# A change to a kernel

A Trainium2 kernel in raw Bass. Each change is traced through the code before it is run; then its result is given, and at the end why.

## The inputs

From the reference program:

~~~python
kernel_name = 'mk_prb_d1_jaxref_r4_610d8c'
~~~

The reference program's inputs, by name, type and shape:

~~~text
L0_attn_x: float32 [1, 2048, 512]
L0_attn_Wq: float32 [512, 512]
L0_attn_Wkv: float32 [512, 256]
L0_attn_Wo: float32 [512, 512]
L0_attn_bo: float32 [512]
L0_ffn_gate_W_packed: int32 [4096, 256]
L0_ffn_gate_scales: float32 [4096, 16]
L0_ffn_up_W_packed: int32 [4096, 256]
L0_ffn_up_scales: float32 [4096, 16]
L0_ffn_down_W_packed: int32 [512, 2048]
L0_ffn_down_scales: float32 [512, 128]
~~~

## The kernel

This version passes the check below. Parts that the changes do not touch are left out, as marked.

~~~python
from contextlib import ExitStack
import numpy as np
import concourse.bass as bass
from concourse import mybir
F32 = mybir.dt.float32
F32R = mybir.dt.float32r
F16 = mybir.dt.float16
BF16 = mybir.dt.bfloat16
I32 = mybir.dt.int32
ALU = mybir.AluOpType
ACT = mybir.ActivationFunctionType
AX = mybir.AxisListType
RMAX = bass.bass_isa.ReduceOp.max
P = 128
T, C = 2048, 512
HEADS, KVH, HD = 16, 4, 32
# ... lines 17 to 20 left out
KT = C // P
CH = 512
NCH = T // CH
TPC = CH // P
# ... lines 25 to 27 left out
WORDS = GROUP * C // 2 // P
SB = WORDS * 2 // BLOCK
assert NG == HEADS
AUG = 8
NB = 2
XS = 2.0 ** 4
WS = 2.0 ** 8
NIB = 2.0 ** 14
IS = 2.0 ** -10
LIM = 2.0 ** 60
# ... lines 38 to 44 stand in the diff
    for c in range(NCH):
        d = TPC * c
        out += [(c, [(j, 0, 0)], CH) for j in range(d + 1)]
        out.append((c, [(d + 1, 0, P), (d + 3, 3 * P, 3 * P)], CH))
        out.append((c, [(d + 2, 0, 2 * P)], 2 * P))
    return out
BLOCKS = score_blocks()
NBLK = len(BLOCKS)
BLK_END = [sum(b[0] <= c for b in BLOCKS) for c in range(NCH)]
MAXP = [(c, i, m) for c in range(NCH) for i in range(TPC) for m in range(c + 1)]
NMAX = len(MAXP)
MAX_END = [sum(m[0] <= c for m in MAXP) for c in range(NCH)]
MAX_PER_SLOT = [2, 2, 2, 2, 2, 2] + [2, 1] * 4 + [2, 1] * 5 + [1]
# ... lines 58 to 63 stand in the diff
def ffn_pieces():
    out = []
    for w in range(NCH):
        for a in range(2):
            out += [("gate", w, a, 0), ("gate", w, a, 1), ("up", w, a, 0), ("up", w, a, 1)]
            if w:
                out += [("down", w - 1, 2 * a, 0), ("down", w - 1, 2 * a + 1, 0)]
    return out + [("down", NCH - 1, t, 0) for t in range(TPC)]
PIECES = ffn_pieces()
assert len(PIECES) == SLOTS
def build(nc, x, Wq, Wkv, Wo, bo, packed, scales, augq, augk, out):
    x_d = x.rearrange("b t c -> (b t) c")
    out_d = out.rearrange("b t c -> (b t) c")
    q_s = nc.dram_tensor("q_parts", [2, HEADS * HD, T], F32, kind="Internal").ap()
    k_s = nc.dram_tensor("k_parts", [2, KVH * HD, T], F32, kind="Internal").ap()
# ... lines 79 to 81 left out
    with ExitStack() as ctx:
        def sb(name, shape, dt, c=ctx):
            return c.enter_context(nc.sbuf_tensor(name, shape, dt))
        def bank(name, c=ctx):
            return c.enter_context(nc.psum_tensor(name, [P, CH], F32))
        def sem(name):
            return ctx.enter_context(nc.semaphore(name))
# ... lines 89 to 91 left out
        ident = sb("ident", [P, P], F32)
        identb = sb("identb", [P, P], BF16)
        mask_ts = sb("mask_ts", [P, P], BF16)
# ... lines 95 to 101 left out
def preamble(nc, e):
    (x_d, Wq, Wkv, scales, augq, augk, q_s, k_s, v_s, aug_s) = (
        e[n] for n in ("x_d", "Wq", "Wkv", "scales", "augq", "augk", "q_s", "k_s", "v_s", "aug_s"))
    xh, xl, acc, ident, identb, mask_ts, mask_st, sc, tab, oscale = (
        e[n] for n in ("xh", "xl", "acc", "ident", "identb", "mask_ts", "mask_st", "sc", "tab", "oscale"))
    with ExitStack() as ctx:
        def sb(name, shape, dt):
            return ctx.enter_context(nc.sbuf_tensor(name, shape, dt))
        def sem(name):
            return ctx.enter_context(nc.semaphore(name))
        xin = [sb(f"xin{i}", [P, TPC, C], F32) for i in range(2)]
# ... lines 113 to 118 left out
        vt = sb("vt", [P, TPC, KVH, 2, HD], F32R)
        augf = sb("augf", [P, T], F32)
        augr = sb("augr", [P, T], F32R)
        stats = sb("stats", [P, TPC, 6], F32)
        mv = sb("mv", [P, TPC, 2], F32)
        ve = sb("ve", [P, TPC], F32)
        sd = sb("sd", [P, TPC], F32)
        rs = sb("rs", [P, TPC], F32)
        nt_ = sb("nt_", [P, TPC], F32)
# ... lines 128 to 135 left out
        turn = [ctx.enter_context(nc.psum_tensor(f"turn{i}", [P, CH], F32)) for i in range(2)]
        proj = [ctx.enter_context(nc.psum_tensor(f"proj{i}", [P, CH], F32)) for i in range(2)]
        vps = ctx.enter_context(nc.psum_tensor("vps", [P, CH], F32))
# ... lines 139 to 166 left out
        with nc.Block() as block:
            @block.sync
            def _(sp):
# ... lines 170 to 186 left out
                for c in range(NCH):
                    cols = slice(c * CH, (c + 1) * CH)
                    if c + 2 < NCH:
                        load_x(c + 2)
                    for m in range(NPROJ):
                        n = NPROJ * c + m
                        dst = q_s if m < KVH else k_s
                        rows = slice(m * P, (m + 1) * P) if m < KVH else slice(0, P)
                        sp.wait_ge(part_lo, n + 1)
                        sp.dma_start(dst[0, rows, cols], ph[n % 2][:].bitcast(F32)).then_inc(q_out[n % 2], 16)
                        sp.dma_start(dst[1, rows, cols], pl[n % 2][:].bitcast(F32)).then_inc(q_out[n % 2], 16)
                    sp.wait_ge(v_lo, c + 1)
                    for g in range(KVH):
                        sp.dma_start(v_s[g, :, TPC * c:TPC * (c + 1), :],
# ... lines 201 to 206 left out
            def _(pool):
                nc.gpsimd.memset(ident[:], 0.0).then_inc(pool_step, 1)
                nc.gpsimd.memset(mask_ts[:], 0.0).then_inc(pool_step, 1)
# ... lines 210 to 218 left out
                nc.gpsimd.tensor_copy(identb[:], ident[:]).then_inc(ident_done, 1)
# ... lines 220 to 223 left out
            def _(pe):
                pe.wait_ge(ident_done, 1)
                for c in range(NCH):
# ... lines 227 to 230 left out
                    for k in range(KT):
# ... lines 232 to 235 left out
                        for j in range(TPC):
                            mm = nc.tensor.transpose(turn[n % 2][:, j * P:(j + 1) * P],
                                                     xin[c % 2][:, j, k * P:(k + 1) * P], ident[:])
                        mm.then_inc(turned, 1)
# ... lines 240 to 242 left out
                    for m in range(NPROJ):
# ... lines 244 to 246 left out
                        for k in range(KT):
# ... lines 248 to 251 left out
                            mm = nc.tensor.matmul(proj[n % 2][:], lhs, xt[c % 2][:, k, :],
                                                  start=(k == 0), stop=(k == KT - 1))
                        mm.then_inc(projected, 1)
                    if c >= 1:
                        pe.wait_ge(v_lo, c)
                    for j in range(TPC):
                        for k in range(KT):
                            mm = nc.tensor.matmul(vps[:, j * P:(j + 1) * P], xt[c % 2][:, k, j * P:(j + 1) * P],
                                                  wkv[:, k, KVH * HD:], start=(k == 0), stop=(k == KT - 1))
                    mm.then_inc(v_sum, 1)
            @block.scalar
            def _(act):
# ... lines 264 to 267 left out
                for c in range(NCH):
                    cols = slice(c * CH, (c + 1) * CH)
                    if c >= 2:
                        act.wait_ge(v_sum, c - 1)
                    for k in range(KT):
                        n = KT * c + k
                        act.wait_ge(turned, n + 1)
                        nc.scalar.activation(xt[c % 2][:, k, :], turn[n % 2][:], ACT.Copy).then_inc(xt_done, 1)
                        nc.scalar.activation(xh[:, k, cols], turn[n % 2][:], ACT.Copy, scale=XS).then_inc(xh_done, 1)
                    if c + 1 < NCH:
                        root(c + 1)
                    for m in range(NPROJ):
# ... lines 280 to 283 left out
                        nc.scalar.activation(ph[n % 2][:], proj[n % 2][:], ACT.Copy,
# ... lines 285 to 289 left out
                    nc.scalar.activation(vt[:, :, :, 0, :], vps[:].rearrange("p (j g d) -> p j g d", j=TPC, g=KVH),
                                         ACT.Copy).then_inc(v_hi, 1)
            @block.vector
            def _(dve):
# ... lines 294 to 298 left out
                def layer_norm(c):
                    xc = xin[c % 2]
                    dve.wait_ge(x_in[c % 2], 16 * (c // 2 + 1))
                    for j in range(TPC):
                        last = nc.vector.bn_stats(stats[:, j, :], xc[:, j, :])
                    link(last)
                    for j in range(TPC):
                        last = nc.vector.bn_aggr(mv[:, j, :], stats[:, j, :])
                    link(last)
                    if c:
                        dve.wait_ge(sqrt_done, c)
                    link(nc.vector.tensor_scalar(ve[:], mv[:, :, 1], EPS, None, ALU.add))
# ... lines 311 to 313 left out
                    link(nc.vector.tensor_tensor(nt_[:], rs[:], rs[:], ALU.mult))
                    link(nc.vector.tensor_tensor(nt_[:], nt_[:], ve[:], ALU.mult))
                    link(nc.vector.tensor_scalar(nt_[:], nt_[:], -0.5, 1.5, ALU.mult, ALU.add))
                    link(nc.vector.tensor_tensor(rs[:], rs[:], nt_[:], ALU.mult))
                    for j in range(TPC):
                        last = nc.vector.tensor_scalar(xc[:, j, :], xc[:, j, :], mv[:, j, 0:1], rs[:, j:j + 1],
                                                       ALU.subtract, ALU.mult)
                    last.then_inc(xn_done, 1)
                def powers(src, dst, idst, step):
                    link(nc.vector.tensor_reduce(dst, src, AX.X, ALU.max))
                    link(nc.vector.tensor_reduce(idst, src, AX.X, ALU.min))
                    link(nc.vector.scalar_tensor_tensor(dst, idst, -1.0, dst, ALU.mult, ALU.max))
                    link(nc.vector.tensor_scalar(dst, dst, 1 / LIM, LIM, ALU.max, ALU.min))
                    link(nc.vector.tensor_scalar(dst.bitcast(I32), dst.bitcast(I32), 0x7F800000, None, ALU.bitwise_and))
                    link(nc.vector.tensor_scalar(idst.bitcast(I32), dst.bitcast(I32), -1.0, float(254 << 23),
                                                 ALU.mult, ALU.add))
                def scale_tables():
                    dve.wait_ge(sc_in, 48)
                    for m in range(2):
                        src = sraw[m][:].rearrange("p (t b) -> p t b", b=C // BLOCK)
                        powers(src, big[m][:], inv[m][:], 0)
                        link(nc.vector.scalar_tensor_tensor(
                            sc[m][:].rearrange("p g (a b) -> p (g a) b", a=2), src, NIB * WS,
                            inv[m][:].unsqueeze(2).broadcast_to([P, 2 * NG, C // BLOCK]), ALU.mult, ALU.mult))
                    src = sraw[2][:].rearrange("p (k b) -> p k b", k=KT)
                    powers(src, big[2][:], inv[2][:], 0)
                    for k in range(KT):
                        link(nc.vector.tensor_scalar(
                            sc[2][:].rearrange("p g (k b) -> p k g b", k=KT)[:, k],
                            src[:, k, :].rearrange("p (g b) -> p g b", g=NG), inv[2][:, k:k + 1], NIB * WS,
                            ALU.mult, ALU.mult))
                    rows = big[0][:].rearrange("p (g a) -> p g a", a=2)
                    link(nc.vector.tensor_scalar(tab[:, :, 0:2], rows, float(np.sqrt(GELU_A)) / (XS * WS), None, ALU.mult))
                    link(nc.vector.tensor_scalar(tab[:, :, 2:4], rows, GELU_C / (XS * WS), None, ALU.mult))
                    link(nc.vector.tensor_tensor(rr[:], big[0][:], big[1][:], ALU.mult))
                    nc.vector.tensor_reduce(rmax[:], rr[:], AX.X, ALU.max).then_inc(rmax_done, 1)
                    dve.wait_ge(rall_done, 1)
                    link(nc.vector.tensor_scalar(rinv[:].bitcast(I32), rall[:].bitcast(I32), -1.0, float(254 << 23),
                                                 ALU.mult, ALU.add))
                    link(nc.vector.tensor_scalar(tab[:, :, 4:6], rr[:].rearrange("p (g a) -> p g a", a=2),
                                                 rinv[:, 0:1], None, ALU.mult))
                    link(nc.vector.tensor_scalar(oscale[:], big[2][:], rall[:, 0:1], 1 / (WS * IS), ALU.mult, ALU.mult))
# ... lines 356 to 363 left out
                for c in range(NCH):
                    cols = slice(c * CH, (c + 1) * CH)
                    for k in range(KT):
                        n = KT * c + k
                        dve.wait_ge(xh_done, n + 1)
                        nc.vector.scalar_tensor_tensor(xl[:, k, cols], turn[n % 2][:], XS, xh[:, k, cols],
                                                       ALU.mult, ALU.subtract).then_inc(xl_done, 1)
                    if c + 1 < NCH:
                        layer_norm(c + 1)
                    for m in range(NPROJ):
# ... lines 374 to 377 left out
                        nc.vector.scalar_tensor_tensor(
                            pl[n % 2][:], proj[n % 2][:],
                            float(np.float32(1 / np.sqrt(np.float32(HD)))) if m < KVH else 1.0,
                            ph[n % 2][:].bitcast(F32), ALU.mult, ALU.subtract).then_inc(part_lo, 1)
                    dve.wait_ge(v_hi, c + 1)
                    nc.vector.tensor_tensor(vt[:, :, :, 1, :], vps[:].rearrange("p (j g d) -> p j g d", j=TPC, g=KVH),
# ... lines 384 to 387 left out
def main_loop(nc, e):
    packed, augk = e["packed"], e["augk"]
    q_s, k_s, v_s, aug_s, o_s = (e[n] for n in ("q_s", "k_s", "v_s", "aug_s", "o_s"))
    xh, xl, acc, ident, identb, mask_ts, mask_st, sc, tab = (
        e[n] for n in ("xh", "xl", "acc", "ident", "identb", "mask_ts", "mask_st", "sc", "tab"))
    with ExitStack() as ctx:
        def sb(name, shape, dt):
            return ctx.enter_context(nc.sbuf_tensor(name, shape, dt))
        def bank(name):
            return ctx.enter_context(nc.psum_tensor(name, [P, CH], F32))
        def sem(name):
            return ctx.enter_context(nc.semaphore(name))
        raw = [sb(f"raw{m}", [P, WORDS], I32) for m in range(3)]
        dec = sb("dec", [P, 2, WORDS], I32)
        wf = sb("wf", [P, 2 * WORDS], F32)
        wh = [sb(f"wh{b}", [P, 3, 2, C], F16) for b in range(2)]
        wl = [sb(f"wl{b}", [P, 3, 2, C], F16) for b in range(2)]
        cur = [sb(f"cur{b}", [P, 6], F32) for b in range(2)]
# ... lines 406 to 409 left out
        qst = sb("qst", [P, NCH, CH], F32R)
# ... lines 411 to 414 left out
        phi = [sb(f"phi{i}", [P, CH], F32R) for i in range(PP)]
        plo = [sb(f"plo{i}", [P, CH], F32R) for i in range(PP)]
        mxp = [sb(f"mxp{i}", [P, TPC, NCH], F32) for i in range(2)]
        mxc = sb("mxc", [P, TPC], F32)
        nmx = sb("nmx", [P, TPC, NB], F32)
        bhi = sb("bhi", [NB, CH], F32R)
        keep = sb("keep", [NB, 1], F32)
        oraw = [sb(f"oraw{i}", [3 * HD, CH], F32) for i in range(2)]
# ... lines 423 to 428 stand in the diff
        const_in = sem("const_in")
        const_r = sem("const_r")
        keep_in = sem("keep_in")
        o_out = [sem(f"o_out{i}") for i in range(2)]
        gate_done = sem("gate_done")
        up_done = sem("up_done")
        down_done = sem("down_done")
        max_done = sem("max_done")
# ... lines 437 to 447 left out
        exp_done = sem("exp_done")
        phi_done = sem("phi_done")
        plo_done = sem("plo_done")
        bhi_done = sem("bhi_done")
        brow_done = sem("brow_done")
        oraw_done = sem("oraw_done")
        red_done = sem("red_done")
# ... lines 455 to 461 left out
        wl_done = sem("wl_done")
# ... lines 463 to 466 left out
        SEEDED = (gelu_done, prod_done, acc_done, red_done, brow_done, exp_done, oraw_done, plo_done, il_done,
                  pv_done, down_done, mxc_done, maxt_done, square_done, *o_out)
        def after(signals):
            return signals + 1
        def since(base, k, ring):
            return base + max(k - ring + 1, 0)
        GU = 2 * NCH
        ND = NCH * TPC
        def decode_step(dve, m, step, g, before, n_w):
            if step == 0:
                dve.wait_ge(raw_in[m], (before + 1) * 16)
# ... lines 478 to 482 left out
            if step == 2:
                dve.wait_ge(dec_step, before * 9 + m * 3 + 2)
                nc.vector.tensor_scalar(dec[:].rearrange("p a w -> p (a w)"), dec[:].rearrange("p a w -> p (a w)"),
                                        0x8E00, None, ALU.bitwise_and).then_inc(dec_step, 1)
            if step >= 3:
                b = step - 3
                if b == 0:
                    dve.wait_ge(dec_step, before * 9 + m * 3 + 3)
                    dve.wait_ge(wturn_done, before * 6 + 2 * m)
                codes = dec[:, b].bitcast(F16).rearrange("p (s j two) -> p s j two", j=BLOCK // 2, two=2)[:, :, :, 0]
                nc.vector.tensor_tensor(
# ... lines 494 to 517 stand in the diff
            def _(sp):
                def load_raw(m, g):
                    if m < 2:
                        src = packed[m].rearrange("(g a p) w -> g p a w", a=2, p=P)[bass.ds(g, 1)]
                        dst = raw[m][:].rearrange("p (a w) -> p a w", a=2)
                    else:
                        src = packed[2].rearrange("(k p) (g w) -> g p k w", p=P, w=GROUP // 2)[bass.ds(g, 1)]
                        dst = raw[m][:].rearrange("p (k w) -> p k w", k=KT)
                    sp.dma_start(dst, src.rearrange("o p a w -> (o p) a w")).then_inc(raw_in[m], 16)
                def load_kv(i, b):
                    g = i // REP
                    for part, at in ((0, HD), (0, 2 * HD), (1, 3 * HD)):
                        sp.dma_start(kst[b][at:at + HD, :].bitcast(F32), k_s[part, bass.ds(g * HD, HD), :]).then_inc(kv_in[b], 16)
                    sp.dma_start(vst[b][:, :, 0:2 * HD].bitcast(F32), v_s[bass.ds(g, 1)].rearrange("o p t d -> (o p) t d")
                                 ).then_inc(kv_in[b], 16)
                def load_q(i, c):
                    cols = slice(c * CH, (c + 1) * CH)
                    sp.dma_start(qst[0:AUG, c, :].bitcast(F32), aug_s[bass.ds(i * AUG, AUG), cols]).then_inc(q_in[c], 16)
                    for part, at in ((0, HD), (1, 2 * HD), (0, 3 * HD)):
                        sp.dma_start(qst[at:at + HD, c, :].bitcast(F32), q_s[part, bass.ds(i * HD, HD), cols]).then_inc(q_in[c], 16)
# ... lines 538 to 552 left out
                def body(i, par, pair):
                    nxt = (i + 1) % HEADS
                    sp.wait_ge(pv_done, after(i * NBLK))
                    load_kv(nxt, 1 - par)
                    for c in range(NCH):
                        sp.wait_ge(score_done, i * NBLK + BLK_END[c])
# ... lines 559 to 565 left out
                def store_o(i, c):
                    sp.wait_ge(oraw_done, after(i * NCH + c + 1))
# ... lines 568 to 576 left out
                for b in range(2):
                    sp.wait_ge(o_out[b], after(48 * HEADS * NCH // 2))
            @block.tensor
            def _(pe):
                for m in range(3):
                    for a in range(2):
                        turn_weights(pe, m, a, 0, None)
                def body(i, par, pair):
                    def mlp(s, half):
                        kind, w, a, part = PIECES[s]
                        if kind == "down":
                            n = w * TPC + a
                            dst = down_ps[n % 2]
                            for q in range(3 * half, 3 * half + 3):
                                if q == 0:
                                    pe.wait_ge(ih_done, i * GU + 2 * w + 2)
                                    pe.wait_ge(acc_done, after(since(i * ND, n, 2)))
                                b, term = q // 3, q % 3
                                if term == 2:
                                    pe.wait_ge(il_done, after(i * GU + 2 * w + b + 1))
                                lhs = (ih, ih, il)[term][w % 2][:, b, a * P:(a + 1) * P]
                                rhs = (wh, wl, wh)[term][par][:, 2, b, :]
                                mm = nc.tensor.matmul(dst[:], lhs, rhs, start=(q == 0), stop=(q == 5))
                            if half:
                                mm.then_inc(down_done, 1)
                            return
                        m = 0 if kind == "gate" else 1
                        dst = gate_ps if m == 0 else up_ps
                        n = 2 * w + a
                        for q in range(6 * part + 3 * half, 6 * part + 3 * half + 3):
                            if q == 0:
                                pe.wait_ge(gelu_done if m == 0 else prod_done, after(i * GU + n))
                            k, term = q // 3, q % 3
                            lhs = (wh, wl, wh)[term][par][:, m, a, k * P:(k + 1) * P]
                            rhs = (xh, xh, xl)[term][:, k, w * CH:(w + 1) * CH]
                            mm = nc.tensor.matmul(dst[:], lhs, rhs, start=(q == 0), stop=(q == 11))
                        if part and half:
                            mm.then_inc(gate_done if m == 0 else up_done, 1)
                    def maximum(n):
# ... lines 616 to 641 stand in the diff
                            diag = j >= TPC * c
                            mm = nc.tensor.matmul(score_ps[:, col:col + width], kst[par][:, j * P:(j + 1) * P],
                                                  qst[:, c, tok:CH], start=True, stop=True,
                                                  skip_group_check=True)
                            if diag:
                                mm = nc.tensor.matmul(score_ps[:, col:col + P], identb[:], mask_st[:], start=False,
                                                      stop=True, skip_group_check=True)
                        mm.then_inc(score_done, 1)
                    def values(n):
                        c, tiles, _ = BLOCKS[n]
                        if n == 0 or BLOCKS[n - 1][0] != c:
                            pe.wait_ge(oraw_done, after(i * NCH + c))
                        pe.wait_ge(phi_done, i * NBLK + n + 1)
                        pe.wait_ge(plo_done, after(i * NBLK + n + 1))
                        for src in (phi, plo):
                            for j, col, tok in tiles:
                                width = CH - tok
                                mm = nc.tensor.matmul(
                                    o_ps[0:3 * HD, tok:CH], vst[par][:, j, :], src[n % PP][:, col:col + width],
                                    start=(j == 0 and src is phi), stop=(n == BLK_END[c] - 1 and src is plo),
                                    skip_group_check=True)
                        mm.then_inc(pv_done, 1)
# ... lines 664 to 676 stand in the diff
                        if s in TURN_MAX_AT:
# ... lines 678 to 684 stand in the diff
                for m in range(3):
                    for a in range(2):
                        weights_hi(act, m, a, 0, 0)
                def body(i, par, pair):
                    def square(n):
                        a = n % 2
                        act.wait_ge(gate_done, i * GU + n + 1)
                        act.wait_ge(prod_done, after(since(i * GU, n, 2)))
                        nc.scalar.activation(gl[a][:], gate_ps[:], ACT.Square,
                                             scale=cur[par][:, a:a + 1]).then_inc(square_done, 1)
                    def tanh(n):
                        a = n % 2
                        act.wait_ge(inner_done, i * GU + n + 1)
                        nc.scalar.activation(gl[a][:], gl[a][:], ACT.Tanh,
                                             scale=cur[par][:, 2 + a:3 + a]).then_inc(tanh_done, 1)
                    def exp(n):
                        cols = BLOCKS[n][2]
                        act.wait_ge(score_done, i * NBLK + n + 1)
                        act.wait_ge(plo_done, after(since(i * NBLK, n, PR)))
                        nc.scalar.activation(p32[n % PR][:, 0:cols], score_ps[:, 0:cols], ACT.Exp).then_inc(exp_done, 1)
# ... lines 705 to 711 stand in the diff
                        nc.scalar.activation(oraw[c % 2][:], o_ps[0:3 * HD, :], ACT.Copy).then_inc(oraw_done, 1)
                    act.wait_ge(cur_done, i + 1)
                    for s in range(SLOTS + 2):
                        if s - 1 in TURN_MAX_AT:
# ... lines 716 to 723 stand in the diff
                            m, a = TURN_W_AT[s - 1]
# ... lines 725 to 733 stand in the diff
                for b in range(2):
                    nc.vector.memset(kst[b][0:HD, :].bitcast(F32), 0.0).then_inc(keep_in, 1)
                nc.vector.memset(qst[0:HD, :, :].bitcast(F32), 0.0).then_inc(keep_in, 1)
                dve.wait_ge(keep_in, 3)
                for c in range(NCH):
                    dve.wait_ge(const_in, 16 * (c + 1))
                    for b in range(2):
                        last = nc.vector.tensor_copy(kst[b][0:AUG, c * CH:(c + 1) * CH], p32[0][0:AUG, :])
                    last.then_inc(const_r, 1)
                nc.vector.memset(vst[0][:, :, 2 * HD:].bitcast(F32), 1.0).then_inc(const_r, 1)
                nc.vector.memset(vst[1][:, :, 2 * HD:].bitcast(F32), 1.0).then_inc(const_r, 1)
                nc.vector.tensor_scalar(keep[:], ident[0:NB, 1:2], -1.0, None, ALU.mult).then_inc(const_r, 1)
                nc.vector.tensor_copy(cur[0][:], tab[:, 0, :]).then_inc(cur_done, 1)
# ... lines 747 to 751 left out
                def body(i, par, pair):
                    nxt = (i + 1) % HEADS
                    def inner(n):
                        a = n % 2
                        dve.wait_ge(square_done, after(i * GU + n + 1))
                        nc.vector.scalar_tensor_tensor(gl[a][:], gl[a][:], 1.0, gate_ps[:], ALU.add, ALU.mult
                                                       ).then_inc(inner_done, 1)
                    def gelu(n):
                        a = n % 2
                        dve.wait_ge(tanh_done, i * GU + n + 1)
                        nc.vector.scalar_tensor_tensor(gl[a][:], gl[a][:], 1.0, gate_ps[:], ALU.add, ALU.mult
                                                       ).then_inc(gelu_done, 1)
                    def product(n):
                        a = n % 2
                        dve.wait_ge(up_done, i * GU + n + 1)
                        dve.wait_ge(gelu_done, after(i * GU + n + 1))
                        dve.wait_ge(il_done, after(since(i * GU, n, 2)))
                        nc.vector.scalar_tensor_tensor(prod[a][:], gl[a][:], 0.5 * IS / (XS * WS) ** 2, up_ps[:],
                                                       ALU.mult, ALU.mult).then_inc(prod_done, 1)
                    def product_hi(n):
                        w, a = n // 2, n % 2
                        dve.wait_ge(prod_done, after(i * GU + n + 1))
                        if a == 0:
                            dve.wait_ge(down_done, after(i * ND + max(TPC * (w - 1), 0)))
                        nc.vector.tensor_copy(ih[w % 2][:, a, :], prod[a][:]).then_inc(ih_done, 1)
                    def accumulate(n):
                        dve.wait_ge(down_done, after(i * ND + n + 1))
                        nc.vector.tensor_tensor(acc[:, n, :], down_ps[n % 2][:], acc[:, n, :], ALU.add
                                                ).then_inc(acc_done, 1)
                    def reduce(n):
                        c, t, m = MAXP[n]
                        cols = (t + 1) * P if m == c else CH
# ... lines 784 to 790 stand in the diff
                        nc.vector.tensor_reduce(mxc[:], mxp[c % 2][:, :, 0:c + 1], AX.X, ALU.max).then_inc(mxc_done, 1)
                        dve.wait_ge(mxc_done, after(i * NCH + c + 1))
                        dve.wait_ge(maxt_done, after(i * NCH + c))
                        nc.vector.tensor_scalar(nmx[:], mxc[:].unsqueeze(2).broadcast_to([P, TPC, NB]), -1.0, None,
                                                ALU.mult).then_inc(nmx_done, 1)
# ... lines 796 to 802 stand in the diff
                        dve.wait_ge(pv_done, after(since(i * NBLK, n, PP)))
# ... lines 804 to 826 stand in the diff
                                negate_max(MAXP[MAX_AT[s][1]][0])
                        gate = PIECES[s - 2] if 2 <= s else ("", 0, 0, 0)
                        if gate[0] == "gate" and gate[3]:
                            gelu(2 * gate[1] + gate[2])
                        if s == DECODE_FIRST:
                            dve.wait_ge(gelu_done, after(i * GU))
                            dve.wait_ge(square_done, after(i * GU))
                            dve.wait_ge(wl_done, (i + 1) * 6)
                            nc.vector.tensor_copy(cur[1 - par][:], tab[:, bass.ds(nxt, 1), :].rearrange("p o c -> p (o c)")
# ... lines 836 to 842 left out
            def _(pool):
                def body(i, par, pair):
                    def prob_lo(n):
                        cols = BLOCKS[n][2]
                        pool.wait_ge(phi_done, i * NBLK + n + 1)
                        pool.wait_ge(pv_done, after(since(i * NBLK, n, PP)))
                        nc.gpsimd.tensor_tensor(plo[n % PP][:, 0:cols], p32[n % PR][:, 0:cols],
                                                phi[n % PP][:, 0:cols].bitcast(F32), ALU.subtract).then_inc(plo_done, 1)
                    def product_lo(n):
                        w, a = n // 2, n % 2
                        pool.wait_ge(ih_done, i * GU + n + 1)
                        pool.wait_ge(down_done, after(i * ND + max(TPC * (w - 1), 0)))
                        nc.gpsimd.tensor_tensor(il[w % 2][:, a, :], prod[a][:], ih[w % 2][:, a, :], ALU.subtract
                                                ).then_inc(il_done, 1)
# ... lines 857 to 864 stand in the diff
    x_d, out_d, Wo, bo, o_s = (e[n] for n in ("x_d", "out_d", "Wo", "bo", "o_s"))
    acc, ident, oscale = (e[n] for n in ("acc", "ident", "oscale"))
    with ExitStack() as ctx:
        def sb(name, shape, dt):
            return ctx.enter_context(nc.sbuf_tensor(name, shape, dt))
        def sem(name):
            return ctx.enter_context(nc.semaphore(name))
        wo = sb("wo", [P, KVH, C], F32)
# ... lines 873 to 877 left out
        xr = [sb(f"xr{i}", [P, TPC, C], F32) for i in range(2)]
        row_ps = ctx.enter_context(nc.psum_tensor("row_ps", [P, C], F32))
        y_ps = [ctx.enter_context(nc.psum_tensor(f"y_ps{i}", [P, C], F32)) for i in range(4)]
# ... lines 881 to 892 left out
        with nc.Block() as block:
            @block.sync
            def _(sp):
# ... lines 896 to 900 left out
                for c in range(NCH):
                    b = c % 2
                    if c >= 2:
                        sp.wait_ge(y_done, TPC * (c - 1))
# ... lines 905 to 911 left out
            def _(act):
                for c in range(NCH):
                    act.wait_ge(sum_done, TPC * (c + 1))
# ... lines 915 to 919 left out
            def _(pe):
                pe.wait_ge(diag_done, KT + 1)
                for k in range(KT):
                    mm = nc.tensor.matmul(row_ps[:, k * P:(k + 1) * P], ones[:], diag[:, k, :], start=True, stop=True)
                mm.then_inc(row_done, 1)
                pe.wait_ge(wo_in, 16 * HEADS)
                for c in range(NCH):
                    pe.wait_ge(o_done, c + 1)
                    for t in range(TPC):
                        n = TPC * c + t
                        if n >= 4:
                            pe.wait_ge(y_read, n - 3)
                        for g in range(KVH):
                            mm = nc.tensor.matmul(y_ps[n % 4][:], o3[c % 2][:, 0, g, t * P:(t + 1) * P], wo[:, g, :],
                                                  start=(g == 0), stop=(g == KVH - 1))
                        mm.then_inc(y_done, 1)
            @block.vector
            def _(dve):
# ... lines 938 to 943 left out
                for k in range(KT):
                    nc.vector.tensor_scalar(diag[:, k, :], ident[:], oscale[:, k:k + 1], None, ALU.mult
# ... lines 946 to 949 left out
                def heads(c):
# ... lines 951 to 953 left out
                    link(nc.vector.tensor_tensor(flat[0], flat[0], flat[1], ALU.add))
                    link(nc.vector.reciprocal(flat[2], flat[2]))
                    nc.vector.tensor_tensor(flat[0], flat[0], flat[2], ALU.mult).then_inc(o_done, 1)
                heads(0)
                for c in range(NCH):
# ... lines 959 to 962 left out
                    for t in range(TPC):
                        n = TPC * c + t
                        link(nc.vector.tensor_tensor(acc[:, n, :], acc[:, n, :], orow[:], ALU.mult))
                        link(nc.vector.tensor_tensor(xr[b][:, t, :], xr[b][:, t, :], bias[:], ALU.add))
                        link(nc.vector.tensor_tensor(acc[:, n, :], acc[:, n, :], xr[b][:, t, :], ALU.add))
                        dve.wait_ge(y_done, n + 1)
                        ins = nc.vector.tensor_tensor(xr[b][:, t, :], y_ps[n % 4][:], acc[:, n, :], ALU.add)
# ... lines 970 to 995 left out
def kernel(**inputs):
# ... lines 997 to 1003 left out
    for name, a in given.items():
# ... lines 1005 to 1007 left out
    build(nc, ap["L0_attn_x"], ap["L0_attn_Wq"], ap["L0_attn_Wkv"], ap["L0_attn_Wo"], ap["L0_attn_bo"],
          [ap[f"L0_ffn_{m}_W_packed"] for m in ("gate", "up", "down")],
          [ap[f"L0_ffn_{m}_scales"] for m in ("gate", "up", "down")], ap["augq"], ap["augk"], out)
    r = _run(nc, [arrays], core_ids=[0])
    return r.results[0]["out_0_dram"]
~~~

## The check

Each version is built for the chip and then run in the instruction-level simulator with its race detector on. The run must end, and the outputs must be finite and agree with the reference within bounds. A version can fail by a data race, a semaphore race, a deadlock, NaN or inf, wrong values, a read of memory that it has not written, or a refusal by the build. The simulator fills memory that was never written with NaN and refuses most reads of bytes that still belong to an earlier tile.

## Change 1, to the kernel above

~~~diff
--- before.py
+++ after.py
@@ -38,7 +38,6 @@
 GELU_C = 0.7978845608028654
 GELU_A = 0.044715
 SLOTS = 48
-SCORE_FROM = 6
 PV_LAG = 3
 def score_blocks():
     out = []
@@ -58,6 +57,11 @@
 MAX_AT = [list(range(sum(MAX_PER_SLOT[:s]), sum(MAX_PER_SLOT[:s + 1]))) for s in range(SLOTS)]
 assert sum(MAX_PER_SLOT) == NMAX
 TURN_MAX_AT = {3: 0, 7: 1, 14: 2, 25: 3}
+SCORE_SLOTS = [s for s in range(6, SLOTS) if s - 1 not in TURN_MAX_AT][:NBLK]
+SCORE_AT = {s: n for n, s in enumerate(SCORE_SLOTS)}
+BLOCKS_BY_TURN = [sum(s <= turn for s in SCORE_SLOTS) for turn in TURN_MAX_AT]
+VALUES_AT = {s + PV_LAG: n for s, n in SCORE_AT.items()}
+assert max(VALUES_AT) < SLOTS
 DECODE_FROM = {26: 0, 31: 1, 36: 2}
 DECODE_AT = {s + i: (m, i) for s, m in DECODE_FROM.items() for i in range(5)}
 TURN_W_AT = {31: (0, 0), 32: (0, 1), 36: (1, 0), 37: (1, 1), 41: (2, 0), 42: (2, 1)}
@@ -423,6 +427,7 @@
         gate_ps, up_ps, turn_ps, max_ps, score_ps, o_ps = (
             bank(n) for n in ("gate_ps", "up_ps", "turn_ps", "max_ps", "score_ps", "o_ps"))
         down_ps = [bank(f"down_ps{i}") for i in range(2)]
+        pair_ps = (max_ps, turn_ps)
         raw_in = [sem(f"raw_in{m}") for m in range(3)]
         kv_in = [sem(f"kv_in{b}") for b in range(2)]
         q_in = [sem(f"q_in{c}") for c in range(NCH)]
@@ -494,24 +499,25 @@
                     wf[:].rearrange("p (s j two) -> p s j two", j=BLOCK // 2, two=2)[:, :, :, b], codes,
                     sc[m][:, bass.ds(g, 1), :].rearrange("p o s -> p (o s)").unsqueeze(2).broadcast_to([P, SB, BLOCK // 2]),
                     ALU.mult).then_inc(wf_done, 1)
-        def turn_weights(pe, m, a, before, brows):
+        def turn_weights(pe, m, a, before, maxima):
             pe.wait_ge(wf_done, before * 6 + 2 * m + 2)
-            pe.wait_ge(wl_done, before * 6 + 2 * m + a)
-            if brows is not None:
-                pe.wait_ge(brow_done, after(brows))
+            if maxima is not None or 2 * m + a >= 2:
+                pe.wait_ge(wl_done, before * 6 + 2 * m + a - 1)
+            if maxima is not None:
+                pe.wait_ge(red_done, after(maxima))
             for k in range(KT):
                 at = a * C + k * P if m < 2 else k * GROUP + a * P
-                mm = nc.tensor.transpose(turn_ps[:, k * P:(k + 1) * P], wf[:, at:at + P], ident[:])
+                mm = nc.tensor.transpose(pair_ps[a][:, k * P:(k + 1) * P], wf[:, at:at + P], ident[:])
             mm.then_inc(wturn_done, 1)
         def weights_hi(act, m, a, before, b):
             act.wait_ge(wturn_done, before * 6 + 2 * m + a + 1)
             if m == 2:
                 act.wait_ge(cur_done, before + 1)
-            nc.scalar.activation(wh[b][:, m, a, :], turn_ps[:], ACT.Copy,
+            nc.scalar.activation(wh[b][:, m, a, :], pair_ps[a][:], ACT.Copy,
                                  scale=1.0 if m < 2 else cur[b][:, 4 + a:5 + a]).then_inc(wh_done, 1)
         def weights_lo(dve, m, a, before, b):
             dve.wait_ge(wh_done, before * 6 + 2 * m + a + 1)
-            nc.vector.scalar_tensor_tensor(wl[b][:, m, a, :], turn_ps[:], 1.0 if m < 2 else cur[b][:, 4 + a:5 + a],
+            nc.vector.scalar_tensor_tensor(wl[b][:, m, a, :], pair_ps[a][:], 1.0 if m < 2 else cur[b][:, 4 + a:5 + a],
                                            wh[b][:, m, a, :], ALU.mult, ALU.subtract).then_inc(wl_done, 1)
         with nc.Block() as block:
             @block.sync
@@ -616,26 +622,26 @@
                         c, t, m = MAXP[n]
                         if t == 0 and m == 0:
                             pe.wait_ge(q_in[c], (i + 1) * 64)
-                        pe.wait_ge(red_done, after(i * NMAX + n))
+                        pe.wait_ge(red_done, after(since(i * NMAX, n, 2)))
+                        dst = pair_ps[n % 2]
                         diag = m == c
                         cols = (t + 1) * P if diag else CH
-                        nc_mm = nc.tensor.matmul(max_ps[:, 0:cols], qst[:, c, t * P:(t + 1) * P],
+                        mm = nc.tensor.matmul(dst[:, 0:cols], qst[:, c, t * P:(t + 1) * P],
                                                  kst[par][:, m * CH:m * CH + cols], start=True, stop=True)
                         if diag:
-                            nc_mm = nc.tensor.matmul(max_ps[:, cols - P:cols], identb[:], mask_ts[:], start=False,
+                            mm = nc.tensor.matmul(dst[:, cols - P:cols], identb[:], mask_ts[:], start=False,
                                                      stop=True, skip_group_check=True)
-                        nc_mm.then_inc(max_done, 1)
+                        mm.then_inc(max_done, 1)
                     def turn_max(c):
                         pe.wait_ge(nmx_done, i * NCH + c + 1)
-                        pe.wait_ge(brow_done, after(i * NCH + c))
-                        pe.wait_ge(wl_done, (i + 1) * 6)
+                        pe.wait_ge(exp_done, after(i * NBLK + BLOCKS_BY_TURN[c]))
                         for t in range(TPC):
-                            mm = nc.tensor.transpose(turn_ps[0:NB, t * P:(t + 1) * P], nmx[:, t, :], ident[:])
+                            mm = nc.tensor.transpose(score_ps[0:NB, t * P:(t + 1) * P], nmx[:, t, :], ident[:])
                         mm.then_inc(maxt_done, 1)
                     def score(n):
                         c, tiles, _ = BLOCKS[n]
-                        if n == 0 or BLOCKS[n - 1][0] != c:
-                            pe.wait_ge(brow_done, after(i * NCH + c + 1))
+                        if n in BLOCKS_BY_TURN:
+                            pe.wait_ge(brow_done, after(i * NCH + BLOCKS_BY_TURN.index(n) + 1))
                         pe.wait_ge(exp_done, after(i * NBLK + n))
                         for at, (j, col, tok) in enumerate(tiles):
                             width = CH - tok
@@ -664,13 +670,13 @@
                     pe.wait_ge(kv_in[par], (pair + 1) * 64)
                     pe.wait_ge(wl_done, (i + 1) * 6)
                     for s in range(SLOTS):
-                        if 0 <= s - SCORE_FROM < NBLK:
-                            score(s - SCORE_FROM)
+                        if s in SCORE_AT:
+                            score(SCORE_AT[s])
                         if MAX_AT[s]:
                             maximum(MAX_AT[s][0])
                         mlp(s, 0)
-                        if 0 <= s - SCORE_FROM - PV_LAG < NBLK:
-                            values(s - SCORE_FROM - PV_LAG)
+                        if s in VALUES_AT:
+                            values(VALUES_AT[s])
                         if len(MAX_AT[s]) > 1:
                             maximum(MAX_AT[s][1])
                         mlp(s, 1)
@@ -678,7 +684,7 @@
                             turn_max(TURN_MAX_AT[s])
                         if s in TURN_W_AT:
                             m, a = TURN_W_AT[s]
-                            turn_weights(pe, m, a, i + 1, (i + 1) * NCH)
+                            turn_weights(pe, m, a, i + 1, (i + 1) * NMAX)
                 loop(pe, body)
             @block.scalar
             def _(act):
@@ -705,7 +711,7 @@
                     def max_hi(c):
                         act.wait_ge(maxt_done, after(i * NCH + c + 1))
                         act.wait_ge(brow_done, after(i * NCH + c))
-                        nc.scalar.activation(bhi[:], turn_ps[0:NB, :], ACT.Copy).then_inc(bhi_done, 1)
+                        nc.scalar.activation(bhi[:], score_ps[0:NB, :], ACT.Copy).then_inc(bhi_done, 1)
                     def o_copy(c):
                         act.wait_ge(pv_done, after(i * NBLK + BLK_END[c]))
                         act.wait_ge(o_out[c % 2], after((i * 2 + c // 2) * 48))
@@ -716,8 +722,8 @@
                             max_hi(TURN_MAX_AT[s - 1])
                         if 1 <= s <= SLOTS and PIECES[s - 1][0] == "gate" and PIECES[s - 1][3]:
                             square(2 * PIECES[s - 1][1] + PIECES[s - 1][2])
-                        if 0 <= s - SCORE_FROM < NBLK:
-                            exp(s - SCORE_FROM)
+                        if s in SCORE_AT:
+                            exp(SCORE_AT[s])
                         if 2 <= s and PIECES[s - 2][0] == "gate" and PIECES[s - 2][3]:
                             tanh(2 * PIECES[s - 2][1] + PIECES[s - 2][2])
                         if s - 1 in TURN_W_AT:
@@ -725,9 +731,8 @@
                             if (m, a) == (0, 0):
                                 act.wait_ge(down_done, after(i * ND))
                             weights_hi(act, m, a, i + 1, 1 - par)
-                        n = s - SCORE_FROM - PV_LAG
-                        if 0 <= n < NBLK and n + 1 in BLK_END:
-                            o_copy(BLOCKS[n][0])
+                        if VALUES_AT.get(s, -1) + 1 in BLK_END:
+                            o_copy(BLOCKS[VALUES_AT[s]][0])
                 loop(act, body)
             @block.vector
             def _(dve):
@@ -784,7 +789,7 @@
                         dve.wait_ge(max_done, i * NMAX + n + 1)
                         if t == 0 and m == 0:
                             dve.wait_ge(mxc_done, after(since(i * NCH, c, 2)))
-                        nc.vector.tensor_reduce(mxp[c % 2][:, t, m:m + 1], max_ps[:, 0:cols], AX.X, ALU.max
+                        nc.vector.tensor_reduce(mxp[c % 2][:, t, m:m + 1], pair_ps[n % 2][:, 0:cols], AX.X, ALU.max
                                                 ).then_inc(red_done, 1)
                     def negate_max(c):
                         dve.wait_ge(red_done, after(i * NMAX + MAX_END[c]))
@@ -796,7 +801,7 @@
                     def max_rows(c):
                         dve.wait_ge(bhi_done, i * NCH + c + 1)
                         nc.vector.scalar_tensor_tensor(qst[0:NB, c, :], bhi[:].bitcast(F32), keep[:, 0:1],
-                                                       turn_ps[0:NB, :], ALU.mult, ALU.add).then_inc(brow_done, 1)
+                                                       score_ps[0:NB, :], ALU.mult, ALU.add).then_inc(brow_done, 1)
                     def prob_hi(n):
                         cols = BLOCKS[n][2]
                         dve.wait_ge(exp_done, after(i * NBLK + n + 1))
@@ -804,23 +809,24 @@
                         nc.vector.tensor_copy(phi[n % PP][:, 0:cols], p32[n % PR][:, 0:cols]).then_inc(phi_done, 1)
                     dve.wait_ge(acc_done, after(i * ND))
                     for s in range(SLOTS + 2):
-                        gate = PIECES[s - 1] if 1 <= s <= SLOTS else ("", 0, 0, 0)
-                        if gate[0] == "up" and gate[3]:
-                            product(2 * gate[1] + gate[2])
-                        if gate[0] == "down":
-                            accumulate(gate[1] * TPC + gate[2])
+                        last = PIECES[s - 1] if 1 <= s <= SLOTS else ("", 0, 0, 0)
+                        n = 2 * last[1] + last[2]
+                        if last[0] == "down":
+                            accumulate(last[1] * TPC + last[2])
+                        if s < SLOTS and MAX_AT[s]:
+                            reduce(MAX_AT[s][0])
+                        if last[0] == "up" and last[3]:
+                            product(n)
+                        if last[0] == "gate" and last[3]:
+                            inner(n)
+                        if s < SLOTS and MAX_AT[s] and MAX_AT[s][0] + 1 in MAX_END:
+                            negate_max(MAXP[MAX_AT[s][0]][0])
+                        if s in SCORE_AT:
+                            prob_hi(SCORE_AT[s])
+                        if last[0] == "up" and last[3]:
+                            product_hi(n)
                         if s - 1 in TURN_MAX_AT:
                             max_rows(TURN_MAX_AT[s - 1])
-                        if s < SLOTS and MAX_AT[s]:
-                            reduce(MAX_AT[s][0])
-                            if MAX_AT[s][0] + 1 in MAX_END:
-                                negate_max(MAXP[MAX_AT[s][0]][0])
-                        if gate[0] == "gate" and gate[3]:
-                            inner(2 * gate[1] + gate[2])
-                        if gate[0] == "up" and gate[3]:
-                            product_hi(2 * gate[1] + gate[2])
-                        if 0 <= s - SCORE_FROM < NBLK:
-                            prob_hi(s - SCORE_FROM)
                         if s < SLOTS and len(MAX_AT[s]) > 1:
                             reduce(MAX_AT[s][1])
                             if MAX_AT[s][1] + 1 in MAX_END:
@@ -857,8 +863,8 @@
                     for s in range(SLOTS + 1):
                         if 1 <= s and PIECES[s - 1][0] == "up" and PIECES[s - 1][3]:
                             product_lo(2 * PIECES[s - 1][1] + PIECES[s - 1][2])
-                        if 0 <= s - SCORE_FROM < NBLK:
-                            prob_lo(s - SCORE_FROM)
+                        if s in SCORE_AT:
+                            prob_lo(SCORE_AT[s])
                 loop(pool, body)
 DECODE_FIRST = min(DECODE_FROM)
 def epilogue(nc, e):
~~~

### Trace

1. The diff in order.
 - Constants: `SCORE_FROM` goes; `SCORE_SLOTS`, `SCORE_AT`, `BLOCKS_BY_TURN`, `VALUES_AT` and an assert come.
 - `pair_ps = (max_ps, turn_ps)`: two existing banks under a new name, no new allocation.
 - `turn_weights`, `weights_hi`, `weights_lo`: `pair_ps[a]` replaces `turn_ps`; the wl wait is one lower, and red_done replaces brow_done.
 - `maximum`: writes `pair_ps[n % 2]`, red_done wait with ring 2.
 - `turn_max`: writes `score_ps`; waits on exp_done instead of brow_done and wl_done.
 - `score`: brow_done wait moves to blocks in `BLOCKS_BY_TURN`.
 - PE, ACT and Pool loops: table lookups; `o_copy` via `VALUES_AT`.
 - `max_hi`, `max_rows`: read `score_ps`; `reduce` reads `pair_ps[n % 2]`.
 - DVE loop: reordered.

2. Tables. Chunks have 3, 7, 11 and 15 blocks, so NBLK = 36 and BLK_END = [3,10,21,36]. NMAX = 40, MAX_END = [4,12,24,40]. `MAX_PER_SLOT` covers slots 0..24: 0,1 in slot 0; 10,11 in slot 5; 23 in slot 13; 39 in slot 24. Score slots skip 8, 15 and 26 (4 is below 6): 6,7,9..14,16..25,27..44, which is 2+6+10+18 = 36. `BLOCKS_BY_TURN` = [0,2,8,18]. Values end at 47, so the assert holds. The chunk starts are blocks 0,3,10,21, so each turn's block count is no later than its chunk's first block.

3. Is qst's row written before score reads it? `max_rows(c)` writes `qst[0:NB, c, :]`. Chunk 1 begins at score(3); score(2) already waits `brow_done` for i*4+2. Chunk 2 begins at 10 and score(8) waited; chunk 3 begins at 21 and score(18) waited. Later PE instructions follow that wait on the same queue. The old maxima of the chunk are finished because nmx needs `red_done` up to MAX_END[c]. Closed.

4. score_ps sharing. turn_max(1), end of slot 7, follows score(0) and score(1). It waits `exp_done, after(i*NBLK + 2)`, which with the seed means two exps of this head are done, so ACT no longer reads the bank. turn_max(0) asks for all exps of earlier heads. Transposes fill columns 0..511 of partitions 0..1, and max_hi and max_rows read just those. ACT reads first; DVE waits `bhi_done` and then reads, so there is no simultaneous bank access, which the Trainium skill's PSUM page calls an error even for two reads. The next score waits brow_done: score(2) at slot 9, score(8) at 16, score(18) at 27, score(0) at 6. exp comes only after that score. Score's first matmul of each tile has start=True, so bits left by the transposes do not matter.

5. What about the dropped `brow_done, after(i*NCH + c)` in turn_max? The previous turn's rows were awaited by the intervening score: score(0) between turns 0 and 1, score(2) between 1 and 2, score(8) between 2 and 3, score(18) before the next head. bhi is guarded by max_hi's own brow wait, and nmx by negate_max's maxt_done wait. Closed.

6. pair_ps among maxima. maximum(n) waits i*40 + max(n-1,0) + 1. n=0 and n=1 need every earlier-head reduction; n=2 needs one, reduce(0), on the same bank 0; n=39 needs 38, so reduce(37), bank 1. reduce(n) reads the same parity and waits max_done n+1. The diagonal matmul with start=False adds in the same bank right after its start=True partner. DVE reads one bank while PE writes the other. Closed.

7. pair_ps between weights and maxima. PE's body begins with `wl_done, (i+1)*6`, so both banks are free for maxima; that also makes turn_max's dropped wl wait redundant. At slot 31 `red_done, after((i+1)*NMAX)` demands all 40 reductions. Weight index w = 2m+a waits for w-1 lows, i.e. index w-2, the same bank. For w=0, before=i+1, it asks (i+1)*6-1, already met. In the prologue w=0 and 1 have no wait on first use; w=2 asks wl 1. weights_lo waits wh_done, so wl also covers the ACT read. ACT may read turn_ps while DVE reads max_ps: different banks. wf stays guarded by `wturn_done, before*6 + 2*m` in decode. wh overwrite keeps its down_done wait. Closed.

8. Deadlock: does DVE's new order block something PE needs? At slot s+1 after a turn, max_rows now stands behind reduce, product, inner, prob_hi and product_hi.
 - Slot 4: reduce(8) needs PE maximum(8), which needs reduce(6) from slot 3. No score in slot 4. product(0) needs up_done from PE slot 3. max_rows(0) needs ACT slot 4 max_hi, which needs PE's slot 3 turn; nmx came at DVE slot 1.
 - Slot 8: reduce(15), product(1), product_hi(1), then max_rows(1). Slot 8 has no score, so prob_hi is absent. PE slot 9 score(2) then proceeds.
 - Slot 15: reduce(26) needs reduce(24), slot 14. No prob_hi. Turn 2 needed nmx from slot 13 and exp(7) of slot 14.
 - Slot 26: no reduce; turn 3 needed nmx from slot 24 and exp(17) of slot 25.
 A prob_hi ahead of max_rows in such a slot would close a cycle; the filter `s - 1 not in TURN_MAX_AT` excludes it.

9. prob_hi ahead of product_hi: can PE stall before the values it needs? A down piece wants ih 2w+2. product_hi(1) runs at DVE slot 8, the first down is slot 12; product_hi(7) at slot 42, the down at 44. Gate(1) at slot 4 wants gelu(0), end of DVE slot 3. The next up at slot 6 wants product(0), slot 4. None falls in the same slot. Pool does product_lo before prob_lo; product_lo wants product_hi, which wants its product, down_done of older pieces, and the prob_hi in front. That prob_hi needs exp, which needs a plo from an earlier slot. PP and PR are left out, but gaps only move values(n) earlier relative to later scores: slot(n) >= slot(n-3)+3. No new cycle.

10. Tail. accumulate(15) is at DVE slot 48, inside `range(SLOTS + 2)`. o_copy: `VALUES_AT.get(s,-1)+1` gives 0 on a miss, not in BLK_END; blocks 2, 9, 20 and 35 give chunks 0 to 3, the last at slot 47. Values of a new chunk wait oraw_done, incremented by ACT in an earlier slot. SP's store and load order is partly left out; it waits on counts, not slots.

11. DVE names: `n` and `last` are local; gelu still takes its own `gate` from `PIECES[s - 2]`, set before use. inner and product never share a slot, as last is one piece. negate for MAX_END 24 at slot 13 follows reduce(23) and waits red_done.

12. Operands: max_rows still has one PSUM tensor (score_ps) plus bhi in SBUF; weights_lo and reduce one each; no GpSimd PSUM operand. Apart from the seed, each semaphore touched by a changed wait keeps a single incrementing engine.

13. Weighing: no fault was found. The riskiest new access is turn_max's transposes into score_ps between scores. It is closed by `pe.wait_ge(exp_done, after(i * NBLK + BLOCKS_BY_TURN[c]))` before it and score's `if n in BLOCKS_BY_TURN` brow wait after it. Hidden SP lines and ring sizes leave a small doubt. The version should pass.

Verdict before the run: it passes the check (chance of passing: 89 in 100).

### Result

The version passed the check.

## Why change 1 passed

A near version deadlocked:

~~~text
DeadlockException: Deadlock detected!
simulate(): machine quiescent with 14 timeline(s) still parked — deadlock:
  Core 0: PE waits for ACT, ACT waits for PE.
  The program has branches, so an instruction said to be still to come may never run.
  Core 0: PE is stuck at I-1558 (Matmult, kernel.py:638): exp_done (Sem158) is 3 and must be >= 4. ACT I-3502 (Activation, kernel.py:709) adds 1 on each pass of its loop, and ACT is stuck in that loop at I-3513; 71 more instructions would add to it.
[cut]
~~~

From that version to this one:

~~~diff
--- before.py
+++ after.py
@@ -60,4 +60,5 @@
 SCORE_SLOTS = [s for s in range(6, SLOTS) if s - 1 not in TURN_MAX_AT][:NBLK]
 SCORE_AT = {s: n for n, s in enumerate(SCORE_SLOTS)}
+BLOCKS_BY_TURN = [sum(s <= turn for s in SCORE_SLOTS) for turn in TURN_MAX_AT]
 VALUES_AT = {s + PV_LAG: n for s, n in SCORE_AT.items()}
 assert max(VALUES_AT) < SLOTS
@@ -634,5 +635,5 @@
                     def turn_max(c):
                         pe.wait_ge(nmx_done, i * NCH + c + 1)
-                        pe.wait_ge(exp_done, after(i * NBLK + (BLK_END[c - 1] if c else 0)))
+                        pe.wait_ge(exp_done, after(i * NBLK + BLOCKS_BY_TURN[c]))
                         for t in range(TPC):
                             mm = nc.tensor.transpose(score_ps[0:NB, t * P:(t + 1) * P], nmx[:, t, :], ident[:])
@@ -640,6 +641,6 @@
                     def score(n):
                         c, tiles, _ = BLOCKS[n]
-                        if n == 0 or BLOCKS[n - 1][0] != c:
-                            pe.wait_ge(brow_done, after(i * NCH + c + 1))
+                        if n in BLOCKS_BY_TURN:
+                            pe.wait_ge(brow_done, after(i * NCH + BLOCKS_BY_TURN.index(n) + 1))
                         pe.wait_ge(exp_done, after(i * NBLK + n))
                         for at, (j, col, tok) in enumerate(tiles):
~~~

The risky place is `score_ps`, which now carries both the score blocks and the transposed maxima. `turn_max` must wait until the blocks already issued have been read, and no longer. `BLOCKS_BY_TURN`, from the code, is [0, 2, 8, 18]: the scores issued on PE by the end of turn slots 3, 7, 14 and 25.

For c = 1 in the first head, the near version waited `BLK_END[c - 1]` = 3 exps, so with the seed `exp_done` had to reach 4. At the end of slot 7 PE had issued only score(0) and score(1). Slot 8 has no score, and score(2) stands in slot 9, behind the turn. The message's "is 3 and must be >= 4" is the seed plus two exps. ACT's matching stop is likely slot 8's `max_hi(1)`, waiting for the transposes; the message does not name its line. The present wait asks for 3, which is met.

The other end is `if n in BLOCKS_BY_TURN`: scores 0, 2, 8 and 18 wait `brow_done`, so the next score overwrites the bank only after `max_rows` has read it. The near version put that wait at blocks 0, 3, 10 and 21, which would have left score(2) unordered with those reads (not run).

The deciding rule comes from the code: an in-order PE queue cannot wait on work that depends on its own later instruction.

On a chip. No chip run of this version is shown, and a pass in the simulator leaves that open.

The trace in hindsight. Step 4 decided it: turn_max(1) needs two exps, score(2) at slot 9 waits for the row, and `max_hi` and `max_rows` finish reading before that. Step 2's counts recount correctly (2+6+10+18 = 36 blocks), and step 8 rightly shows that no `prob_hi` shares a slot with `max_rows`. Step 9 rested in part on the ring sizes `PP` and `PR`, and step 10 on SP's partly left-out order. Step 12's single incrementing engine leaves open who seeds the `SEEDED` semaphores, which is not printed. The pass settles these doubts for the simulator only.

To carry over. When a PSUM bank is shared between two uses on one PE queue, count the earlier uses issued before the switch in program order: the wait must cover those reads and must not depend on a later instruction of that queue, and the first use after the switch must wait for the last read of the other.
